# Token phase: statistics, normalisation, bf16 splitting of q and k, mask transposes and the FFN output projection reordered across the engines' steps

A Trainium2 kernel in raw Bass, reviewed for correctness before it was run.

## The reference

~~~python
import numpy as np
import jax
import jax.numpy as jnp
def _softmax(x, axis=-1):
    return jax.nn.softmax(x, axis=axis)
def _gelu(x):
    return jax.nn.gelu(x, approximate=True)
def _silu(x):
    return jax.nn.silu(x)
def _sigmoid(x):
    return jax.nn.sigmoid(x)
def _layernorm(x, axis=-1, eps=1e-05):
    m = jnp.mean(x, axis=axis, keepdims=True)
    v = jnp.var(x, axis=axis, keepdims=True)
    return (x - m) / jnp.sqrt(v + eps)
def _scatter_add(tgt, idx, src, axis=0):
    return tgt.at[idx].add(src)
def _segment_sum(src, seg, n):
    return jax.ops.segment_sum(src, seg, n)
kernel_name = 'mk_prb_d1_jaxref_r8_773d7e'
def setup_inputs(seed: int=0):
    np.random.seed(seed)
    _w = jnp.asarray
    def _L0_attn_setup():
        import jax, jax.numpy as jnp
        import numpy as np
        import math
        N_HEADS = 16
        DIM = 128
        B, S = (2, 256)
        def _split_heads(x, n_heads):
            b, s, d = x.shape
            dh = d // n_heads
            return x.reshape(b, s, n_heads, dh).transpose(0, 2, 1, 3)
        key = jax.random.key(seed)
        ks = jax.random.split(key, 9)
        std = 0.02
        inp = {'query': jax.random.normal(ks[0], (B, S, DIM), dtype=jnp.float32), 'mask': jnp.ones((B, S), dtype=jnp.int64), 'q_w': jax.random.normal(ks[1], (DIM, DIM), dtype=jnp.float32) * std, 'q_b': jnp.zeros((DIM,), dtype=jnp.float32), 'k_w': jax.random.normal(ks[2], (DIM, DIM), dtype=jnp.float32) * std, 'k_b': jnp.zeros((DIM,), dtype=jnp.float32), 'v_w': jax.random.normal(ks[3], (DIM, DIM), dtype=jnp.float32) * std, 'v_b': jnp.zeros((DIM,), dtype=jnp.float32), 'out_w': jax.random.normal(ks[4], (DIM, DIM), dtype=jnp.float32) * std, 'out_b': jnp.zeros((DIM,), dtype=jnp.float32)}
        return inp
    _L0_attn_in = _L0_attn_setup()
    def _L0_ffn_setup():
        import jax, jax.numpy as jnp
        import numpy as np
        B, S, D_MODEL, D_FF, E, R, TOP_K = (4, 256, 128, 512, 8, 16, 2)
        key = jax.random.key(seed)
        ks = jax.random.split(key, 9)
        sd = 1.0 / np.sqrt(D_MODEL)
        return {'hidden_states': jax.random.normal(ks[0], (B, S, D_MODEL), jnp.float32), 'wi': jax.random.normal(ks[1], (D_FF, D_MODEL), jnp.float32) * sd, 'bi': jax.random.normal(ks[2], (D_FF,), jnp.float32) * 0.01, 'wo': jax.random.normal(ks[3], (D_MODEL, D_FF), jnp.float32) * (1.0 / np.sqrt(D_FF)), 'bo': jax.random.normal(ks[4], (D_MODEL,), jnp.float32) * 0.01, 'lora_A': jax.random.normal(ks[5], (E, R, D_MODEL), jnp.float32) * sd, 'lora_B': jax.random.normal(ks[6], (E, D_FF, R), jnp.float32) * 0.02, 'gate_w': jax.random.normal(ks[7], (E, D_MODEL), jnp.float32) * sd, 'gate_b': jax.random.normal(ks[8], (E,), jnp.float32) * 0.01}
    _L0_ffn_in = _L0_ffn_setup()
    _d = {'L0_attn_query': _L0_attn_in['query'], 'L0_attn_mask': _L0_attn_in['mask'], 'L0_attn_q_w': _L0_attn_in['q_w'], 'L0_attn_q_b': _L0_attn_in['q_b'], 'L0_attn_k_w': _L0_attn_in['k_w'], 'L0_attn_k_b': _L0_attn_in['k_b'], 'L0_attn_v_w': _L0_attn_in['v_w'], 'L0_attn_v_b': _L0_attn_in['v_b'], 'L0_attn_out_w': _L0_attn_in['out_w'], 'L0_attn_out_b': _L0_attn_in['out_b'], 'L0_ffn_wi': _L0_ffn_in['wi'], 'L0_ffn_bi': _L0_ffn_in['bi'], 'L0_ffn_wo': _L0_ffn_in['wo'], 'L0_ffn_bo': _L0_ffn_in['bo'], 'L0_ffn_lora_A': _L0_ffn_in['lora_A'], 'L0_ffn_lora_B': _L0_ffn_in['lora_B'], 'L0_ffn_gate_w': _L0_ffn_in['gate_w'], 'L0_ffn_gate_b': _L0_ffn_in['gate_b']}
    _x0 = _d['L0_attn_query']
    _d['L0_attn_query'] = jax.random.normal(jax.random.fold_in(jax.random.key(seed), 1), (2, 2048, 128), dtype=_x0.dtype)
    del _x0
    return _d
def reference(L0_attn_query, L0_attn_mask, L0_attn_q_w, L0_attn_q_b, L0_attn_k_w, L0_attn_k_b, L0_attn_v_w, L0_attn_v_b, L0_attn_out_w, L0_attn_out_b, L0_ffn_wi, L0_ffn_bi, L0_ffn_wo, L0_ffn_bo, L0_ffn_lora_A, L0_ffn_lora_B, L0_ffn_gate_w, L0_ffn_gate_b):
    def _L0_attn_ref(query, mask, q_w, q_b, k_w, k_b, v_w, v_b, out_w, out_b):
        import jax, jax.numpy as jnp
        import numpy as np
        import math
        N_HEADS = 16
        DIM = 128
        B, S = (2, 256)
        def _split_heads(x, n_heads):
            b, s, d = x.shape
            dh = d // n_heads
            return x.reshape(b, s, n_heads, dh).transpose(0, 2, 1, 3)
        b, s, d = query.shape
        h = N_HEADS
        dh = d // h
        scale = math.sqrt(dh)
        q = _split_heads(query @ q_w.T + q_b, h) / scale
        k = _split_heads(query @ k_w.T + k_b, h)
        v = _split_heads(query @ v_w.T + v_b, h)
        scores = jnp.einsum('bhqd,bhkd->bhqk', q, k)
        attn = jax.nn.softmax(scores.astype(jnp.float32), axis=-1).astype(query.dtype)
        ctx = jnp.einsum('bhqk,bhkd->bhqd', attn, v)
        ctx = ctx.transpose(0, 2, 1, 3).reshape(b, s, d)
        out = ctx @ out_w.T + out_b
        return out
    def _L0_ffn_ref(hidden_states, wi, bi, wo, bo, lora_A, lora_B, gate_w, gate_b):
        import jax, jax.numpy as jnp
        import numpy as np
        B, S, D_MODEL, D_FF, E, R, TOP_K = (4, 256, 128, 512, 8, 16, 2)
        logits = jnp.einsum('bsd,ed->bse', hidden_states, gate_w) + gate_b
        scores = jax.nn.softmax(logits, axis=-1)
        top_v, top_i = jax.lax.top_k(scores, TOP_K)
        val_sum = top_v.sum(axis=-1)
        out = jnp.zeros_like(hidden_states)
        for e in range(E):
            count = (top_i == e).sum(axis=-1).astype(hidden_states.dtype)
            gate = count * val_sum
            inter = jnp.einsum('bsd,fd->bsf', hidden_states, wi) + bi + jnp.einsum('bsr,fr->bsf', jnp.einsum('bsd,rd->bsr', hidden_states, lora_A[e]), lora_B[e])
            h = jax.nn.relu(inter)
            expert_out = jnp.einsum('bsf,df->bsd', h, wo) + bo
            out = out + gate[..., None] * expert_out
        return out
    x = L0_attn_query
    xn = _layernorm(x, axis=-1)
    x = x + _L0_attn_ref(xn, L0_attn_mask, L0_attn_q_w, L0_attn_q_b, L0_attn_k_w, L0_attn_k_b, L0_attn_v_w, L0_attn_v_b, L0_attn_out_w, L0_attn_out_b) + _L0_ffn_ref(xn, L0_ffn_wi, L0_ffn_bi, L0_ffn_wo, L0_ffn_bo, L0_ffn_lora_A, L0_ffn_lora_B, L0_ffn_gate_w, L0_ffn_gate_b)
    return x
_drawn_inputs = setup_inputs
def setup_inputs(seed=0):
    import zlib
    import numpy as np
    out = dict(_drawn_inputs(seed))
    spreads = {'L0_attn_q_b': (0.0, 0.8),
     'L0_attn_k_b': (0.0, 0.8),
     'L0_attn_v_b': (0.0, 0.466),
     'L0_attn_out_b': (0.0, 0.1)}
    factors = {'L0_attn_q_w': 8.0,
     'L0_attn_k_w': 8.0,
     'L0_attn_v_w': 8.0,
     'L0_attn_out_w': 3.511,
     'L0_ffn_bi': 8.0,
     'L0_ffn_bo': 6.355,
     'L0_ffn_gate_b': 8.0}
    for name, (base, spread) in spreads.items():
        noise = np.random.default_rng([zlib.crc32(name.encode()), seed]).standard_normal(out[name].shape)
        drawn = base * np.exp(spread * noise) if base else spread * noise
        out[name] = jnp.asarray(drawn.astype(out[name].dtype))
    for name, factor in factors.items():
        out[name] = (out[name] * factor).astype(out[name].dtype)
    return out
~~~

## The kernel before

This version passed the check below.

~~~python
from contextlib import ExitStack
import concourse.bass as bass
from concourse import mybir
F32 = mybir.dt.float32
BF16 = mybir.dt.bfloat16
ALU = mybir.AluOpType
ACT = mybir.ActivationFunctionType
AX = mybir.AxisListType
P = 128
D = 128
H = 16
DH = D // H
B = 2
S = 2048
T = B * S
E, R = 8, 16
F = 512
FC = F // P
G = 512
GT = G // P
NG = T // G
EPS = 1e-5
SCALE = float(DH) ** -0.5
NPART = 3
Q_PART = (0, 0, 0, 1, 1, 2)
K_PART = (0, 1, 2, 0, 1, 0)
NSLOT = len(Q_PART)
DOTS = NSLOT * DH
HG = 4
NHG = H // HG
QC = S // G
NCH = B * NHG * QC
KT = S // P
KC = S // G
TILES = KT * HG
MAXOPS = 2 * KT
LEAD = 7
VW = DH + 1
W3 = D + E + E * R
LINKS = 21
class Chain:
    def __init__(self, engine, sem):
        self.engine, self.sem, self.base, self.n = engine, sem, 0, 0
    def link(self, ins):
        self.n += 1
        ins.then_inc(self.sem, 1)
        self.engine.wait_ge(self.sem, self.base + self.n)
def tokens_block(nc, io, keep):
    with ExitStack() as ctx:
        sb = lambda name, shape, dt=F32: ctx.enter_context(nc.sbuf_tensor(name, shape, dt))
        ps = lambda name, shape: ctx.enter_context(nc.psum_tensor(name, shape, F32))
        sem = lambda name: ctx.enter_context(nc.semaphore(name))
        x, ident, v_aug, y_tok = keep["x"], keep["ident"], keep["v_aug"], keep["y_tok"]
        wq, wk = sb("wq", [P, D]), sb("wk", [P, D])
        w3 = sb("w3", [P, W3])
        wi, lora_b, wo = sb("wi", [P, F]), sb("lora_b", [P, F]), sb("wo", [P, FC, D])
        qb, kb, qbs, bi = sb("qb", [P, 1]), sb("kb", [P, 1]), sb("qbs", [P, 1]), sb("bi", [P, FC])
        vb_row, gb_row, bo_row, ob_row = sb("vb_row", [P, D]), sb("gb_row", [P, E]), sb("bo_row", [P, D]), sb("ob_row", [P, D])
        bo2_row, rank_w = sb("bo2_row", [P, D]), sb("rank_w", [P, E])
        stats, mv, rstd = sb("stats", [P, GT, 6]), sb("mv", [P, GT, 2]), sb("rstd", [P, GT])
        var_eps, eps, minus_half = sb("var_eps", [P, GT]), sb("eps", [P, GT]), sb("minus_half", [P, GT])
        xn = sb("xn", [P, GT, D])
        xnT = [sb(f"xnT{i}", [P, G]) for i in range(2)]
        qk32, rest = sb("qk32", [P, 2, G]), sb("rest", [P, 2, G])
        parts = sb("parts", [P, 2, NPART, G], BF16)
        raw = sb("raw", [P, GT, W3])
        lg, ex, sc, sc2, eq = (sb(n, [P, GT, E]) for n in ("lg", "ex", "sc", "sc2", "eq"))
        mask = [sb(f"mask{s}", [P, GT, E]) for s in range(2)]
        mx, sm, m1, m2, wmax = (sb(n, [P, GT]) for n in ("mx", "sm", "m1", "m2", "wmax"))
        vs = [sb(f"vs{i}", [P, GT]) for i in range(2)]
        am = [sb(f"am{s}", [P, GT, E * R]) for s in range(2)]
        amT = [[sb(f"amT{i}{s}", [P, G]) for s in range(2)] for i in range(2)]
        xob = [sb(f"xob{i}", [P, GT, D]) for i in range(2)]
        hs = [[sb(f"hs{f}{s}", [P, G]) for s in range(2)] for f in range(2)]
        hT = sb("hT", [P, FC, G])
        y1, y2 = sb("y1", [P, GT, D]), sb("y2", [P, GT, D])
        psA = ps("psA", [P, G])
        psQK = ps("psQK", [P, 2, G])
        psV = ps("psV", [P, 2, G])
        psZ = ps("psZ", [P, 2, G])
        psY = ps("psY", [P, GT, D])
        x_first, x_rest, w_loaded, consts = sem("x_first"), sem("x_rest"), sem("w_loaded"), sem("consts")
        stats_ready, rstd_ready, xn_ready = sem("stats_ready"), sem("rstd_ready"), sem("xn_ready")
        xnT_turned, xnT_ready, qk_ps = sem("xnT_turned"), sem("xnT_ready"), sem("qk_ps")
        qk32_ready, hi_ready, rest_ready, mid_ready, parts_ready = (
            sem("qk32_ready"), sem("hi_ready"), sem("rest_ready"), sem("mid_ready"), sem("parts_ready"))
        parts_stored = sem("parts_stored")
        vga_ps, raw_copied, lg_ready, ex_ready, masks_ready = (
            sem("vga_ps"), sem("raw_copied"), sem("lg_ready"), sem("ex_ready"), sem("masks_ready"))
        v_kept, xob_ready, am_ready, amT_turned, amT_ready = (
            sem("v_kept"), sem("xob_ready"), sem("am_ready"), sem("amT_turned"), sem("amT_ready"))
        z_ready, z_read, h_added, y_ps, y_done = sem("z_ready"), sem("z_read"), sem("h_added"), sem("y_ps"), sem("y_done")
        dve_link, pool_link = sem("dve_link"), sem("pool_link")
        passed = sem("passed")
        NW = 15
        NCONST = 7 + E
        def hidden(part):
            if part > FC:
                return []
            pieces = [(part, 0)] * (part < FC) + [(part - 1, 1)] * (part > 0)
            return [(f, s, ORDER.index((f, s)) + 1) for f, s in pieces]
        ORDER = [(0, 0)] + [x for f in range(1, FC) for x in ((f, 0), (f - 1, 1))] + [(FC - 1, 1)]
        def schedule(project, experts, masked):
            def step(g, par, first=False, last=False):
                for part in range(FC):
                    if not first:
                        experts(part, g - 1, 1 - par)
                    project(part, g, par, first, last)
                if not first:
                    experts(FC, g - 1, 1 - par)
                if not first:
                    experts(FC + 1, g - 1, 1 - par)
                masked(g, par, first, last)
            return step
        def run(engine, step, experts, before_loop=None, per_pair=0, chain=None):
            step(0, 0, first=True)
            base = chain.n if chain else 0
            with engine.Fori(0, (NG - 2) // 2) as i:
                if chain:
                    chain.base, chain.n = i * per_pair + base, 0
                step(2 * i + 1, 1)
                step(2 * i + 2, 0)
            if chain:
                assert chain.n == per_pair, chain.n
                chain.base, chain.n = base + per_pair * ((NG - 2) // 2), 0
            step(NG - 1, 1, last=True)
            for part in range(FC + 2):
                experts(part, NG - 1, 1)
        block = ctx.enter_context(nc.Block())
        @block.sync
        def _(sp):
            sp.dma_start(x[:, 0:GT, :], io["x"][:, 0:GT, :]).then_inc(x_first, 16)
            for dst, src in ((wq, io["q_wT"]), (wk, io["k_wT"]), (w3[:, 0:D], io["v_wT"]), (w3[:, D:D + E], io["gate_wT"]),
                             (w3[:, D + E:W3], io["lora_AT"]), (qb, io["q_b"]), (kb, io["k_b"])):
                sp.dma_start(dst if isinstance(dst, bass.AP) else dst[:], src).then_inc(w_loaded, 16)
            sp.dma_start(vb_row[:], io["v_b"].partition_broadcast(P)).then_inc(w_loaded, 16)
            sp.dma_start(gb_row[:], io["gate_b"].partition_broadcast(P)).then_inc(w_loaded, 16)
            sp.dma_start(bo_row[:], io["bo"].partition_broadcast(P)).then_inc(w_loaded, 16)
            sp.dma_start(ob_row[:], io["out_b"].partition_broadcast(P)).then_inc(w_loaded, 16)
            sp.dma_start(x[:, GT:, :], io["x"][:, GT:, :]).then_inc(x_rest, 16)
            sp.dma_start(wi[:], io["wiT"]).then_inc(w_loaded, 16)
            sp.dma_start(bi[:], io["bi"]).then_inc(w_loaded, 16)
            sp.dma_start(lora_b[:], io["lora_BT"]).then_inc(w_loaded, 16)
            sp.dma_start(wo[:], io["woT"]).then_inc(w_loaded, 16)
            with sp.Fori(0, NG) as g:
                sp.wait_ge(parts_ready, g + 1)
                sp.sem_inc(passed, 1)
                for qk in range(2):
                    dst = io["scratch"][qk, :, bass.ds(g // QC, 1), :, bass.ds(g % QC * G, G)]
                    sp.dma_start(dst.rearrange("s b c t -> c (b s) t"), parts[:, qk, :, :]).then_inc(parts_stored, 16)
            sp.wait_ge(parts_stored, 32 * NG)
        @block.gpsimd
        def _(pool):
            pool.memset(ident[:], 0.0).then_inc(consts, 1)
            pool.wait_ge(consts, 1)
            pool.affine_select(out=ident[:], in_=ident[:], compare_op=ALU.not_equal, fill=1.0, base=0,
                               pattern=[[-1, P]], channel_multiplier=1).then_inc(consts, 1)
            pool.memset(v_aug[:, :, :, DH:VW], 1.0).then_inc(consts, 1)
            pool.memset(minus_half[:], -0.5).then_inc(consts, 1)
            pool.memset(eps[:], EPS).then_inc(consts, 1)
            for e in range(E):
                pool.memset(rank_w[:, e:e + 1], float(E - e)).then_inc(consts, 1)
            pool.wait_ge(w_loaded, 16 * NW)
            pool.tensor_scalar(bo2_row[:], bo_row[:], 2.0, None, ALU.mult).then_inc(consts, 1)
            pool.tensor_scalar(qbs[:], qb[:], SCALE, None, ALU.mult).then_inc(consts, 1)
            def norm(g):
                pool.wait_ge(stats_ready, g + 1)
                pool.tensor_tensor(var_eps[:], mv[:, :, 1], eps[:], ALU.add).then_inc(pool_link, 1)
                pool.wait_ge(pool_link, g + 1)
                pool.tensor_tensor(rstd[:], var_eps[:], minus_half[:], ALU.pow).then_inc(rstd_ready, 1)
            def project(part, g, par, first, last):
                if part != 0:
                    return
                if first:
                    pool.wait_ge(x_first, 16)
                else:
                    pool.wait_ge(x_rest, 16)
                    pool.wait_ge(y_done, g)
                xg = x[:, bass.ds(g * GT, GT), :]
                pool.tensor_tensor(xob[par][:], xg, ob_row[:].unsqueeze(1).broadcast_to([P, GT, D]),
                                   ALU.add).then_inc(xob_ready, 1)
                if not last:
                    norm(g + 1)
                pool.wait_ge(raw_copied, 4 * g + 4)
                vdst = v_aug[:, bass.ds(g // QC * NHG, NHG), bass.ds(g % QC * GT * HG, GT * HG), 0:DH]
                for j in range(GT):
                    pool.tensor_tensor(vdst[:, :, j * HG:(j + 1) * HG, :],
                                       raw[:, j, 0:D].rearrange("p (u h d) -> p u h d", u=NHG, d=DH),
                                       vb_row[:].rearrange("p (u h d) -> p u h d", u=NHG, d=DH),
                                       ALU.add).then_inc(v_kept, 1)
            def experts(part, g, par):
                pass
            def masked(g, par, first, last):
                pass
            pool.wait_ge(consts, NCONST)
            norm(0)
            run(pool, schedule(project, experts, masked), experts)
        @block.vector
        def _(dve):
            chain = Chain(dve, dve_link)
            link = chain.link
            bc = lambda a, n=E: a.unsqueeze(2).broadcast_to([P, GT, n])
            def norm(g, first=False):
                if first:
                    dve.wait_ge(x_first, 16)
                else:
                    dve.wait_ge(x_rest, 16)
                    dve.wait_ge(xnT_turned, g)
                for j in range(GT):
                    ins = dve.bn_stats(stats[:, j, :], x[:, bass.ds(g * GT + j, 1), :].rearrange("p a d -> p (a d)"))
                link(ins)
                dve.sem_inc(passed, 1)
                for j in range(GT):
                    ins = dve.bn_aggr(mv[:, j, :], stats[:, j, :])
                ins.then_inc(stats_ready, 1)
                dve.wait_ge(rstd_ready, g + 1)
                for j in range(GT):
                    ins = dve.tensor_scalar(xn[:, j, :], x[:, bass.ds(g * GT + j, 1), :].rearrange("p a d -> p (a d)"),
                                            mv[:, j, 0:1], rstd[:, j:j + 1], ALU.subtract, ALU.mult)
                ins.then_inc(xn_ready, 1)
            def between(g):
                if not (isinstance(g, int) and g >= NG - 1):
                    norm(g + 1)
                if not (isinstance(g, int) and g >= NG):
                    dve.wait_ge(mid_ready, g + 1)
                    dve.tensor_tensor(parts[:, :, 2, :], rest[:], parts[:, :, 1, :], ALU.subtract).then_inc(parts_ready, 1)
            ranks = rank_w[:].unsqueeze(1).broadcast_to([P, GT, E])
            def choose(src, best):
                link(dve.tensor_reduce(best[:], src[:], AX.X, ALU.max))
                link(dve.tensor_tensor(eq[:], src[:], bc(best[:]), ALU.is_equal))
                link(dve.tensor_tensor(eq[:], eq[:], ranks, ALU.mult))
                link(dve.tensor_reduce(wmax[:], eq[:], AX.X, ALU.max))
            def project(part, g, par, first, last):
                if part == 1:
                    dve.wait_ge(raw_copied, 4 * g + 4)
                    if first:
                        dve.wait_ge(consts, NCONST)
                    link(dve.tensor_tensor(lg[:], raw[:, :, D:D + E], gb_row[:].unsqueeze(1).broadcast_to([P, GT, E]), ALU.add))
                    link(dve.tensor_reduce(mx[:], lg[:], AX.X, ALU.max))
                    dve.tensor_tensor(lg[:], lg[:], bc(mx[:]), ALU.subtract).then_inc(lg_ready, 1)
                elif part == 2:
                    dve.wait_ge(ex_ready, g + 1)
                    link(dve.tensor_reduce(sm[:], ex[:], AX.X, ALU.add))
                    link(dve.reciprocal(sm[:], sm[:]))
                    link(dve.tensor_tensor(sc[:], ex[:], bc(sm[:]), ALU.mult))
                    choose(sc, m1)
                    link(dve.tensor_tensor(mask[0][:], eq[:], bc(wmax[:]), ALU.is_equal))
                    link(dve.scalar_tensor_tensor(out=sc2[:], in0=mask[0][:], scalar=-2.0, in1=sc[:],
                                                  op0=ALU.mult, op1=ALU.add))
                    choose(sc2, m2)
                    link(dve.tensor_tensor(vs[par][:], m1[:], m2[:], ALU.add))
                    link(dve.tensor_tensor(eq[:], eq[:], bc(wmax[:]), ALU.is_equal))
                    link(dve.tensor_tensor(mask[1][:], eq[:], mask[0][:], ALU.subtract))
                    if not first:
                        dve.wait_ge(amT_turned, g)
                    for s in range(2):
                        am_op = dve.tensor_tensor(am[s][:].rearrange("p j (e r) -> p j e r", r=R),
                                                  raw[:, :, D + E:W3].rearrange("p j (e r) -> p j e r", r=R),
                                                  mask[s][:].unsqueeze(3).broadcast_to([P, GT, E, R]), ALU.mult)
                    am_op.then_inc(am_ready, 1)
                elif part == 3:
                    dve.wait_ge(hi_ready, g + 1)
                    dve.tensor_tensor(rest[:], qk32[:], parts[:, :, 0, :], ALU.subtract).then_inc(rest_ready, 1)
            def experts(part, g, par):
                for f, s, n in hidden(part):
                    if s == 1:
                        dve.wait_ge(z_read, 8 * g + n + 2)
                        dve.tensor_tensor(hT[:, f, :], hs[f % 2][0][:], hs[f % 2][1][:], ALU.add).then_inc(h_added, 1)
                if part == FC:
                    between(g + 1)
                if part <= FC:
                    return
                dve.wait_ge(y_ps, g + 1)
                link(dve.tensor_tensor(y1[:], psY[:], bo2_row[:].unsqueeze(1).broadcast_to([P, GT, D]), ALU.add))
                link(dve.tensor_tensor(y2[:], y1[:], vs[par][:].unsqueeze(2).broadcast_to([P, GT, D]), ALU.mult))
                dve.wait_ge(xob_ready, g + 1)
                dve.tensor_tensor(y_tok[:, bass.ds(g * GT, GT), :], y2[:], xob[par][:], ALU.add).then_inc(y_done, 1)
            def masked(g, par, first, last):
                if first:
                    between(0)
            dve.sem_inc(h_added, 2)
            dve.sem_inc(y_done, 1)
            norm(0, first=True)
            run(dve, schedule(project, experts, masked), experts, per_pair=2 * LINKS, chain=chain)
        @block.scalar
        def _(act):
            def project(part, g, par, first, last):
                if part == 0:
                    act.wait_ge(xnT_turned, g + 1)
                    if first:
                        act.wait_ge(consts, NCONST)
                        act.wait_ge(w_loaded, 16 * NW)
                    act.copy(xnT[par][:], psA[:]).then_inc(xnT_ready, 1)
                elif part == 1:
                    if not first:
                        act.wait_ge(v_kept, 4 * g)
                        act.wait_ge(am_ready, g)
                    for j in range(GT):
                        act.wait_ge(vga_ps, 4 * g + j + 1)
                        act.copy(raw[:, j, :], psV[:, j % 2, 0:W3]).then_inc(raw_copied, 1)
                elif part == 2:
                    act.wait_ge(lg_ready, g + 1)
                    act.activation(ex[:], lg[:], ACT.Exp).then_inc(ex_ready, 1)
                    act.wait_ge(qk_ps, g + 1)
                    if not first:
                        act.wait_ge(parts_ready, g)
                    act.activation(qk32[:, 0, :], psQK[:, 0, :], ACT.Identity, bias=qbs[:, 0:1], scale=SCALE)
                    act.activation(qk32[:, 1, :], psQK[:, 1, :], ACT.Identity, bias=kb[:, 0:1]).then_inc(qk32_ready, 1)
                    act.wait_ge(qk32_ready, g + 1)
                    if not first:
                        act.wait_ge(parts_stored, 32 * g)
                    act.copy(parts[:, :, 0, :], qk32[:]).then_inc(hi_ready, 1)
                else:
                    act.wait_ge(rest_ready, g + 1)
                    act.copy(parts[:, :, 1, :], rest[:]).then_inc(mid_ready, 1)
            def experts(part, g, par):
                for f, s, n in hidden(part):
                    act.wait_ge(h_added, 4 * g + f + 1)
                    act.wait_ge(z_ready, 8 * g + n)
                    act.activation(hs[f % 2][s][:], psZ[:, f % 2, :], ACT.Relu, bias=bi[:, f:f + 1]).then_inc(z_read, 1)
            def masked(g, par, first, last):
                for s in range(2):
                    act.wait_ge(amT_turned, g + 1)
                    ins = act.copy(amT[par][s][:], psV[:, s, :])
                ins.then_inc(amT_ready, 1)
            act.sem_inc(z_read, 2)
            run(act, schedule(project, experts, masked), experts)
        @block.tensor
        def _(pe):
            def turn_x(g, first):
                pe.wait_ge(xn_ready, g + 1)
                if first:
                    pe.wait_ge(consts, NCONST)
                    pe.wait_ge(w_loaded, 16 * NW)
                else:
                    pe.wait_ge(xnT_ready, g)
                for j in range(GT):
                    mm = pe.transpose(psA[:, j * P:(j + 1) * P], xn[:, j, :], ident[:])
                mm.then_inc(xnT_turned, 1)
            def project(part, g, par, first, last):
                if part == 0:
                    turn_x(g, first)
                elif part == 1:
                    pe.wait_ge(xnT_ready, g + 1)
                    for j in range(GT):
                        if j < 2:
                            if not first:
                                pe.wait_ge(amT_ready, g)
                        else:
                            pe.wait_ge(raw_copied, 4 * g + j - 1)
                        pe.matmul(psV[:, j % 2, 0:W3], xnT[par][:, j * P:(j + 1) * P], w3[:],
                                  start=True, stop=True).then_inc(vga_ps, 1)
                elif part == 2:
                    if not first:
                        pe.wait_ge(hi_ready, g)
                    pe.matmul(psQK[:, 0, :], wq[:], xnT[par][:], start=True, stop=True)
                    pe.matmul(psQK[:, 1, :], wk[:], xnT[par][:], start=True, stop=True).then_inc(qk_ps, 1)
            def experts(part, g, par):
                if part == 0:
                    pe.wait_ge(amT_ready, g + 1)
                for f, s, n in hidden(part):
                    before = ORDER.index((f, 0)) + 1 if s else (ORDER.index((f - 2, 1)) + 1 if f >= 2 else f - 1)
                    pe.wait_ge(z_read, 8 * g + before + 2)
                    z, fs = psZ[:, f % 2, :], slice(f * P, (f + 1) * P)
                    if s == 0:
                        pe.matmul(z, wi[:, fs], xnT[par][:], start=True, stop=False, skip_group_check=True)
                    pe.matmul(z, lora_b[:, fs], amT[par][s][:], start=False, stop=(s == 1),
                              skip_group_check=True).then_inc(z_ready, 1)
                if part <= FC:
                    return
                pe.wait_ge(h_added, 4 * g + 4 + 2)
                for j in range(GT):
                    for f in range(FC):
                        mm = pe.matmul(psY[:, j, :], hT[:, f, j * P:(j + 1) * P], wo[:, f, :],
                                       start=(f == 0), stop=(f == FC - 1))
                mm.then_inc(y_ps, 1)
            def masked(g, par, first, last):
                pe.wait_ge(am_ready, g + 1)
                pe.wait_ge(raw_copied, 4 * g + 4)
                for s in range(2):
                    for j in range(GT):
                        mm = pe.transpose(psV[:, s, j * P:(j + 1) * P], am[s][:, j, :], ident[:])
                mm.then_inc(amT_turned, 1)
            run(pe, schedule(project, experts, masked), experts)
def attention_block(nc, io, keep):
    with ExitStack() as ctx:
        sb = lambda name, shape, dt=F32: ctx.enter_context(nc.sbuf_tensor(name, shape, dt))
        ps = lambda name, shape: ctx.enter_context(nc.psum_tensor(name, shape, F32))
        sem = lambda name: ctx.enter_context(nc.semaphore(name))
        ident, v_aug, ctx_tok = keep["ident"], keep["v_aug"], keep["ctx_tok"]
        kM, kE = ([sb(f"{n}{i}", [P, 2, S], BF16) for i in range(2)] for n in ("kM", "kE"))
        qM, qE = ([sb(f"{n}{i}", [P, 2, 2, G], BF16) for i in range(2)] for n in ("qM", "qE"))
        v = [sb(f"v{i}", [P, TILES * VW]) for i in range(2)]
        probs = sb("probs", [P, 2, HG, G])
        pmax = sb("pmax", [P, 2, 2, GT, KC])
        negmax = sb("negmax", [P, P])
        m_rest = sb("m_rest", [4 * GT, 2, P])
        m_parts = sb("m_parts", [4 * GT, NPART, P], BF16)
        acc_sb = sb("acc_sb", [P, G])
        rden = sb("rden", [P, GT * HG])
        psE = ps("psE", [P, 2, G])
        psM = ps("psM", [P, 2, 2, G])
        psO = ps("psO", [P, G])
        psT = ps("psT", [P, GT, P])
        ones_set = sem("ones_set")
        m_loaded = [sem("m_loaded0"), sem("m_loaded1")]
        e_loaded, rows_loaded = sem("e_loaded"), sem("rows_loaded")
        scores_ready, exp_done, pv_done = sem("scores_ready"), sem("exp_done"), sem("pv_done")
        m_ready, m_done = sem("m_ready"), sem("m_done")
        negmax_ready, negmax_turned, rows_ready, rows_step = (
            sem("negmax_ready"), sem("negmax_turned"), sem("rows_ready"), sem("rows_step"))
        acc_saved, ctx_turned, rden_ready, ctx_done = sem("acc_saved"), sem("ctx_turned"), sem("rden_ready"), sem("ctx_done")
        neg_set, passed = sem("neg_set"), sem("passed")
        NLOAD = 2 * 2 * NSLOT
        NCOPY = 5
        TURN = KT - LEAD + 2
        def chunk_steps(c, par, step, maxima=2, exp_chunk=True, last=False):
            for p in range(1, KT + 1):
                cc, kt, cpar = (c, p, par) if p < KT else (c + 1, 0, 1 - par)
                m = p - 1 + LEAD
                mx = (c + 1, m, 1 - par) if m < KT else (c + 2, m - KT, par)
                if maxima < (1 if m < KT else 2):
                    mx = None
                with_scores = (exp_chunk or p == KT) and not (last and p == KT)
                step(c, par, cc, kt, cpar, with_scores, mx, exp_chunk, p == TURN and maxima >= 1, maxima)
        def all_chunks(engine, step):
            for g in range(LEAD):
                step(-1, 1, -1, -1, 1, False, (0, g, 0), False, False, 2)
            chunk_steps(-1, 1, step, exp_chunk=False)
            with engine.Fori(0, (NCH - 2) // 2) as i:
                chunk_steps(2 * i, 0, step)
                chunk_steps(2 * i + 1, 1, step)
            chunk_steps(NCH - 2, 0, step, maxima=1)
            chunk_steps(NCH - 1, 1, step, maxima=0, last=True)
        block = ctx.enter_context(nc.Block())
        @block.sync
        def _(sp):
            def load_m(c, par):
                unit, qc = c // QC, c % QC
                for sc, dst, which, cols in ((io["scratch"][0], qM, Q_PART, G), (io["scratch"][1], kM, K_PART, S)):
                    for slot in range(NSLOT):
                        src = sc[which[slot]].rearrange("b (u j k d) t -> (b u) k d j t", u=NHG, j=2, k=2)
                        for jj in range(2):
                            part = src[bass.ds(unit, 1), jj, :, :, bass.ds(qc * G, G) if cols == G else slice(0, S)]
                            r = 64 * jj + DH * slot
                            sp.dma_start(dst[par][r:r + DH, jj, :, :] if cols == G else dst[par][r:r + DH, :, :], part.rearrange("a d j t -> (a d) j t")).then_inc(m_loaded[par], 16)
            def copy_e(c, par):
                for jj in range(2):
                    rows = slice(64 * jj, 64 * jj + DOTS)
                    sp.dma_start(kE[par][rows, :, :], kM[par][rows, :, :]).then_inc(e_loaded, 16)
                    sp.dma_start(qE[par][rows, jj, :, :], qM[par][rows, jj, :, :]).then_inc(e_loaded, 16)
                sp.dma_start(v[par][:], v_aug[:, bass.ds(c // QC, 1), :, :].rearrange("p u n w -> p (u n w)")).then_inc(e_loaded, 16)
            def load_rows(par):
                for jj in range(2):
                    for n in range(NPART):
                        r = 64 * jj + DOTS + n
                        sp.dma_start(qE[par][r:r + 1, jj, :, :].rearrange("p j (t q) -> p (j t) q", q=P),
                                     m_parts[2 * GT * jj:2 * GT * (jj + 1), n, :]).then_inc(rows_loaded, 16)
            def chunk(c, par, load=True):
                sp.wait_ge(scores_ready, TILES * c + 1)
                sp.sem_inc(passed, 1)
                sp.wait_ge(pv_done, KT * c + 2)
                sp.sem_inc(passed, 1)
                copy_e(c + 1, 1 - par)
                sp.wait_ge(rows_ready, c + 2)
                load_rows(1 - par)
                if load:
                    sp.wait_ge(e_loaded, 16 * NCOPY * (c + 2))
                    sp.sem_inc(passed, 1)
                    sp.wait_ge(m_ready, MAXOPS * (c + 2))
                    sp.sem_inc(passed, 1)
                    load_m((c + 3) % NCH, 1 - par)
            sp.wait_ge(ones_set, 2)
            load_m(0, 0)
            load_m(1, 1)
            sp.wait_ge(m_loaded[0], 16 * NLOAD)
            copy_e(0, 0)
            sp.wait_ge(rows_ready, 1)
            load_rows(0)
            sp.wait_ge(e_loaded, 16 * NCOPY)
            sp.wait_ge(m_ready, MAXOPS)
            load_m(2, 0)
            with sp.Fori(0, (NCH - 2) // 2) as i:
                chunk(2 * i, 0)
                chunk(2 * i + 1, 1)
            chunk(NCH - 2, 0, load=False)
            sp.wait_ge(m_loaded[0], 16 * NLOAD * (NCH // 2 + 1))
        @block.gpsimd
        def _(pool):
            for t in kM + kE:
                ins = pool.memset(t[:], 1.0)
            ins.then_inc(ones_set, 1)
            pool.wait_ge(ones_set, 1)
            for t in qM + qE:
                ins = pool.memset(t[:], 0.0)
            ins.then_inc(ones_set, 1)
        @block.tensor
        def _(pe):
            def max_scores(mc, mg, mpar, h, jj):
                op = MAXOPS * mc + 2 * mg + h
                n = 2 * mg + h
                j2, qt, kc = n // (GT * KC), n // KC % GT, n % KC
                if n == 0 and jj == 0:
                    pe.wait_ge(m_loaded[mpar], (mc // 2 + 1) * (16 * NLOAD))
                if jj == 0:
                    pe.wait_ge(m_done, op + 1)
                mm = pe.matmul(psM[:, h, jj, :], qM[mpar][:, jj, j2, qt * P:(qt + 1) * P],
                               kM[mpar][:, j2, kc * G:(kc + 1) * G], start=True, stop=True)
                if jj == 1:
                    mm.then_inc(m_ready, 1)
            def scores(cc, kt, cpar, j2, jj):
                if kt == 0 and j2 == 0 and jj == 0:
                    pe.wait_ge(e_loaded, (cc + 1) * (16 * NCOPY))
                    pe.wait_ge(rows_loaded, (cc + 1) * (16 * 2 * NPART))
                pe.wait_ge(exp_done, TILES * cc + HG * kt + 2 * j2 + jj + 1)
                pe.matmul(psE[:, jj, :], kE[cpar][:, j2, kt * P:(kt + 1) * P], qE[cpar][:, jj, j2, :],
                          start=True, stop=True).then_inc(scores_ready, 1)
            def products(c, kt, par):
                if kt == 0:
                    pe.wait_ge(acc_saved, c + 1)
                pe.wait_ge(exp_done, TILES * c + HG * (kt + 1) + 2)
                for g in range(HG):
                    mm = pe.matmul(psO[32 * g:32 * g + VW, :], v[par][:, (HG * kt + g) * VW:(HG * kt + g + 1) * VW],
                                   probs[:, kt % 2, g, :], start=(kt == 0), stop=(kt == KT - 1))
                mm.then_inc(pv_done, 1)
            def step(c, par, cc, kt, cpar, with_scores, mx, exp_chunk, turn, maxima):
                for j2 in range(2):
                    for jj in range(2):
                        if with_scores:
                            scores(cc, kt, cpar, j2, jj)
                    if j2 == 0 and exp_chunk:
                        products(c, (kt - 1) % KT, par)
                if mx:
                    for h in range(2):
                        for jj in range(2):
                            max_scores(*mx, h, jj)
                if turn:
                    pe.wait_ge(negmax_ready, c + 2)
                    if exp_chunk:
                        pe.wait_ge(ctx_done, c + 1)
                    pe.transpose(psT[:, 0, :], negmax[:], ident[:]).then_inc(negmax_turned, 1)
                if exp_chunk and kt == 0:
                    pe.wait_ge(acc_saved, c + 2)
                    if maxima >= 1:
                        pe.wait_ge(rows_ready, c + 2)
                    else:
                        pe.wait_ge(ctx_done, c + 1)
                    for j in range(GT):
                        tr = pe.transpose(psT[:, j, :], acc_sb[:, j * P:(j + 1) * P], ident[:])
                    tr.then_inc(ctx_turned, 1)
            pe.sem_inc(pv_done, 2)
            pe.sem_inc(ctx_turned, 1)
            all_chunks(pe, step)
        @block.scalar
        def _(act):
            def step(c, par, cc, kt, cpar, with_scores, mx, exp_chunk, turn, maxima):
                for j2 in range(2):
                    if with_scores:
                        if j2 == 0:
                            act.wait_ge(pv_done, KT * cc + kt + 1)
                        for jj in range(2):
                            n = TILES * cc + HG * kt + 2 * j2 + jj
                            act.wait_ge(scores_ready, n + 1)
                            act.activation(probs[:, kt % 2, 2 * j2 + jj, :], psE[:, jj, :], ACT.Exp).then_inc(exp_done, 1)
                    if j2 == 0 and kt == 0 and exp_chunk:
                        act.wait_ge(pv_done, KT * (c + 1) + 2)
                        act.wait_ge(ctx_turned, c + 1)
                        act.copy(acc_sb[:], psO[:]).then_inc(acc_saved, 1)
            act.sem_inc(exp_done, 2)
            all_chunks(act, step)
        @block.vector
        def _(dve):
            def step(c, par, cc, kt, cpar, with_scores, mx, exp_chunk, turn, maxima):
                for h in range(2):
                    if not mx:
                        break
                    mc, mg, mpar = mx
                    n = 2 * mg + h
                    j2, qt, kc = n // (GT * KC), n // KC % GT, n % KC
                    dve.wait_ge(m_ready, MAXOPS * mc + n + 1)
                    if n == 0 and (exp_chunk or mc == 1):
                        dve.wait_ge(negmax_ready, mc)
                    dve.tensor_reduce(pmax[:, :, j2, qt, kc], psM[:, h, :, :], AX.X, ALU.max).then_inc(m_done, 1)
                if mx and mx[1] == KT - 1:
                    mc = mx[0]
                    dve.wait_ge(m_done, MAXOPS * (mc + 1) + 2)
                    if exp_chunk:
                        dve.wait_ge(negmax_turned, mc)
                    dve.tensor_reduce(negmax[:, 0:4 * GT].rearrange("p (a b) -> p a b", b=GT),
                                      pmax[:].rearrange("p i j t k -> p (i j) t k"), AX.X, ALU.max,
                                      negate=True).then_inc(negmax_ready, 1)
                if turn:
                    m, rows = c + 1, slice(0, 4 * GT)
                    dve.wait_ge(negmax_turned, m + 1)
                    if exp_chunk:
                        dve.wait_ge(rows_loaded, m * (16 * 2 * NPART))
                    dve.tensor_copy(m_parts[:, 0, :], psT[rows, 0, :]).then_inc(rows_step, 1)
                    dve.wait_ge(rows_step, 3 * m + 1)
                    dve.tensor_tensor(m_rest[:, 0, :], psT[rows, 0, :], m_parts[:, 0, :], ALU.subtract).then_inc(rows_step, 1)
                    dve.wait_ge(rows_step, 3 * m + 2)
                    dve.tensor_copy(m_parts[:, 1, :], m_rest[:, 0, :]).then_inc(rows_step, 1)
                    dve.wait_ge(rows_step, 3 * m + 3)
                    dve.tensor_tensor(m_parts[:, 2, :], m_rest[:, 0, :], m_parts[:, 1, :], ALU.subtract).then_inc(rows_ready, 1)
                if exp_chunk and kt == 0:
                    turned = psT[:].rearrange("p j (g w) -> p (j g) w", g=HG)
                    dve.wait_ge(ctx_turned, c + 2)
                    dve.reciprocal(rden[:].unsqueeze(2), turned[:, :, DH:VW]).then_inc(rden_ready, 1)
                    dve.wait_ge(rden_ready, c + 1)
                    dst = ctx_tok[:, bass.ds(c // QC, 1), bass.ds(c % QC * GT, GT), :]
                    dve.tensor_tensor(dst.rearrange("p u j (g d) -> p (u j) g d", g=HG),
                                      psT[:].rearrange("p j (g w) -> p j g w", g=HG)[:, :, :, 0:DH],
                                      rden[:].rearrange("p (j g) -> p j g", g=HG).unsqueeze(3).broadcast_to([P, GT, HG, DH]),
                                      ALU.mult).then_inc(ctx_done, 1)
            dve.memset(psO[:], 0.0).then_inc(acc_saved, 1)
            dve.memset(negmax[:], 0.0).then_inc(neg_set, 1)
            dve.wait_ge(neg_set, 1)
            dve.sem_inc(m_done, 2)
            dve.sem_inc(ctx_done, 1)
            all_chunks(dve, step)
def output_block(nc, io, keep):
    with ExitStack() as ctx:
        sb = lambda name, shape: ctx.enter_context(nc.sbuf_tensor(name, shape, F32))
        ps = lambda name, shape: ctx.enter_context(nc.psum_tensor(name, shape, F32))
        sem = lambda name: ctx.enter_context(nc.semaphore(name))
        ident, ctx_tok, y_tok = keep["ident"], keep["ctx_tok"], keep["y_tok"]
        out_w = sb("out_w", [P, D])
        ctx_g = [sb(f"ctx_g{i}", [P, GT, D]) for i in range(2)]
        ctxT = [sb(f"ctxT{i}", [P, G]) for i in range(2)]
        res = sb("res", [P, T // P, D])
        psC, psW = ps("psC", [P, 2, G]), ps("psW", [P, 2, GT, D])
        w_loaded, gathered, turned, copied, projected, added, stored = (
            sem(n) for n in ("w_loaded", "gathered", "turned", "copied", "projected", "added", "stored"))
        block = ctx.enter_context(nc.Block())
        @block.sync
        def _(sp):
            sp.dma_start(out_w[:], io["out_wT"]).then_inc(w_loaded, 16)
            for g in range(NG):
                sp.wait_ge(added, g + 1)
                sp.dma_start(io["out"][:, g * GT:(g + 1) * GT, :], res[:, g * GT:(g + 1) * GT, :]).then_inc(stored, 16)
            sp.wait_ge(stored, 16 * NG)
        @block.gpsimd
        def _(pool):
            for g in range(NG):
                if g >= 2:
                    pool.wait_ge(turned, g - 1)
                b, qc = g // QC, g % QC
                src = ctx_tok[:, b * NHG:(b + 1) * NHG, qc * GT:(qc + 1) * GT, :].rearrange("p u j e -> p j u e")
                pool.tensor_copy(ctx_g[g % 2][:].rearrange("p j (u e) -> p j u e", u=NHG), src).then_inc(gathered, 1)
        @block.tensor
        def _(pe):
            def project(g):
                pe.wait_ge(copied, g + 1)
                if g >= 2:
                    pe.wait_ge(added, g - 1)
                for j in range(GT):
                    mm = pe.matmul(psW[:, g % 2, j, :], ctxT[g % 2][:, j * P:(j + 1) * P], out_w[:], start=True, stop=True)
                mm.then_inc(projected, 1)
            pe.wait_ge(w_loaded, 16)
            for g in range(NG):
                pe.wait_ge(gathered, g + 1)
                if g >= 2:
                    pe.wait_ge(copied, g - 1)
                for j in range(GT):
                    tr = pe.transpose(psC[:, g % 2, j * P:(j + 1) * P], ctx_g[g % 2][:, j, :], ident[:])
                tr.then_inc(turned, 1)
                if g >= 1:
                    project(g - 1)
            project(NG - 1)
        @block.scalar
        def _(act):
            for g in range(NG):
                act.wait_ge(turned, g + 1)
                if g >= 2:
                    act.wait_ge(projected, g - 1)
                act.copy(ctxT[g % 2][:], psC[:, g % 2, :]).then_inc(copied, 1)
        @block.vector
        def _(dve):
            for g in range(NG):
                dve.wait_ge(projected, g + 1)
                dve.tensor_tensor(res[:, g * GT:(g + 1) * GT, :], psW[:, g % 2, :, :],
                                  y_tok[:, g * GT:(g + 1) * GT, :], ALU.add).then_inc(added, 1)
def build(nc, io):
    with ExitStack() as ctx:
        sb = lambda name, shape: ctx.enter_context(nc.sbuf_tensor(name, shape, F32))
        keep = {
            "ident": sb("ident", [P, P]),
            "y_tok": sb("y_tok", [P, T // P, D]),
            "ctx_tok": sb("ctx_tok", [P, B * NHG, QC * GT, HG * DH]),
        }
        with ExitStack() as inner:
            isb = lambda name, shape: inner.enter_context(nc.sbuf_tensor(name, shape, F32))
            keep["v_aug"] = isb("v_aug", [P, B * NHG, TILES, VW])
            with nc.sbuf_tensor("x", [P, T // P, D], F32) as x:
                keep["x"] = x
                tokens_block(nc, io, keep)
            attention_block(nc, io, keep)
        output_block(nc, io, keep)
def kernel(L0_attn_query, L0_attn_mask, L0_attn_q_w, L0_attn_q_b, L0_attn_k_w, L0_attn_k_b, L0_attn_v_w, L0_attn_v_b,
           L0_attn_out_w, L0_attn_out_b, L0_ffn_wi, L0_ffn_bi, L0_ffn_wo, L0_ffn_bo, L0_ffn_lora_A, L0_ffn_lora_B,
           L0_ffn_gate_w, L0_ffn_gate_b):
    import numpy as np
    import concourse.bacc as bacc
    from concourse.bass_utils import run_bass_kernel_spmd
    c = np.ascontiguousarray
    lay = {
        "x": c(np.asarray(L0_attn_query)),
        "q_wT": c(np.asarray(L0_attn_q_w).T), "k_wT": c(np.asarray(L0_attn_k_w).T),
        "v_wT": c(np.asarray(L0_attn_v_w).T), "out_wT": c(np.asarray(L0_attn_out_w).T),
        "q_b": c(L0_attn_q_b), "k_b": c(L0_attn_k_b), "v_b": c(L0_attn_v_b), "out_b": c(L0_attn_out_b),
        "gate_wT": c(np.asarray(L0_ffn_gate_w).T), "gate_b": c(L0_ffn_gate_b),
        "wiT": c(np.asarray(L0_ffn_wi).T), "bi": c(np.asarray(L0_ffn_bi).reshape(FC, P).T), "woT": c(np.asarray(L0_ffn_wo).T), "bo": c(L0_ffn_bo),
        "lora_AT": c(np.asarray(L0_ffn_lora_A).reshape(E * R, D).T),
        "lora_BT": c(np.asarray(L0_ffn_lora_B).transpose(0, 2, 1).reshape(E * R, F)),
    }
    nc = bacc.Bacc("TRN2", target_bir_lowering=False, num_devices=1)
    io = {n: nc.dram_tensor(f"in_{n}", a.shape, F32, kind="ExternalInput").ap() for n, a in lay.items()}
    out = nc.dram_tensor("out", (B, S, D), F32, kind="ExternalOutput").ap()
    io["x"] = io["x"].rearrange("b (n p) d -> p (b n) d", p=P)
    io["out"] = out.rearrange("b (n p) d -> p (b n) d", p=P)
    io["woT"] = io["woT"].rearrange("(f p) d -> p f d", p=P)
    io["q_b"] = io["q_b"].unsqueeze(1)
    io["k_b"] = io["k_b"].unsqueeze(1)
    io["scratch"] = nc.dram_tensor("qk_parts", (2, NPART, B, D, S), BF16, kind="Internal").ap()
    build(nc, io)
    r = run_bass_kernel_spmd(nc, [{f"in_{n}": a for n, a in lay.items()}], core_ids=[0])
    return r.results[0]["out"]
~~~

## The change

The token phase runs four engines through one shared step, and the change moves work to points where its inputs are already there. Layer-norm statistics for the next group are taken while the softmax exponent is pending. Normalisation follows later in the step, once GpSimd has had time to produce `rstd`, and the remaining bf16 splitting goes into `masked`, which now precedes the last expert part. The output projection into `psY` is split by hidden chunk: chunks 0 and 1 are multiplied in as soon as their `hT` slices exist, and chunks 2 and 3 after the mask transposes, so TensorE no longer waits for the whole hidden layer.

~~~diff
--- before.py
+++ after.py
@@ -107,11 +107,11 @@
                         experts(part, g - 1, 1 - par)
                     project(part, g, par, first, last)
                 if not first:
                     experts(FC, g - 1, 1 - par)
+                masked(g, par, first, last)
                 if not first:
                     experts(FC + 1, g - 1, 1 - par)
-                masked(g, par, first, last)
             return step
         def run(engine, step, experts, before_loop=None, per_pair=0, chain=None):
             step(0, 0, first=True)
             base = chain.n if chain else 0
@@ -199,9 +199,9 @@
         def _(dve):
             chain = Chain(dve, dve_link)
             link = chain.link
             bc = lambda a, n=E: a.unsqueeze(2).broadcast_to([P, GT, n])
-            def norm(g, first=False):
+            def statistics(g, first=False):
                 if first:
                     dve.wait_ge(x_first, 16)
                 else:
                     dve.wait_ge(x_rest, 16)
@@ -212,19 +212,14 @@
                 dve.sem_inc(passed, 1)
                 for j in range(GT):
                     ins = dve.bn_aggr(mv[:, j, :], stats[:, j, :])
                 ins.then_inc(stats_ready, 1)
+            def normalise(g):
                 dve.wait_ge(rstd_ready, g + 1)
                 for j in range(GT):
                     ins = dve.tensor_scalar(xn[:, j, :], x[:, bass.ds(g * GT + j, 1), :].rearrange("p a d -> p (a d)"),
                                             mv[:, j, 0:1], rstd[:, j:j + 1], ALU.subtract, ALU.mult)
                 ins.then_inc(xn_ready, 1)
-            def between(g):
-                if not (isinstance(g, int) and g >= NG - 1):
-                    norm(g + 1)
-                if not (isinstance(g, int) and g >= NG):
-                    dve.wait_ge(mid_ready, g + 1)
-                    dve.tensor_tensor(parts[:, :, 2, :], rest[:], parts[:, :, 1, :], ALU.subtract).then_inc(parts_ready, 1)
             ranks = rank_w[:].unsqueeze(1).broadcast_to([P, GT, E])
             def choose(src, best):
                 link(dve.tensor_reduce(best[:], src[:], AX.X, ALU.max))
                 link(dve.tensor_tensor(eq[:], src[:], bc(best[:]), ALU.is_equal))
@@ -237,8 +232,10 @@
                         dve.wait_ge(consts, NCONST)
                     link(dve.tensor_tensor(lg[:], raw[:, :, D:D + E], gb_row[:].unsqueeze(1).broadcast_to([P, GT, E]), ALU.add))
                     link(dve.tensor_reduce(mx[:], lg[:], AX.X, ALU.max))
                     dve.tensor_tensor(lg[:], lg[:], bc(mx[:]), ALU.subtract).then_inc(lg_ready, 1)
+                    if not last:
+                        statistics(g + 1)
                 elif part == 2:
                     dve.wait_ge(ex_ready, g + 1)
                     link(dve.tensor_reduce(sm[:], ex[:], AX.X, ALU.add))
                     link(dve.reciprocal(sm[:], sm[:]))
@@ -258,30 +255,31 @@
                                                   raw[:, :, D + E:W3].rearrange("p j (e r) -> p j e r", r=R),
                                                   mask[s][:].unsqueeze(3).broadcast_to([P, GT, E, R]), ALU.mult)
                     am_op.then_inc(am_ready, 1)
                 elif part == 3:
-                    dve.wait_ge(hi_ready, g + 1)
-                    dve.tensor_tensor(rest[:], qk32[:], parts[:, :, 0, :], ALU.subtract).then_inc(rest_ready, 1)
+                    if not last:
+                        normalise(g + 1)
             def experts(part, g, par):
                 for f, s, n in hidden(part):
                     if s == 1:
                         dve.wait_ge(z_read, 8 * g + n + 2)
                         dve.tensor_tensor(hT[:, f, :], hs[f % 2][0][:], hs[f % 2][1][:], ALU.add).then_inc(h_added, 1)
-                if part == FC:
-                    between(g + 1)
                 if part <= FC:
                     return
                 dve.wait_ge(y_ps, g + 1)
                 link(dve.tensor_tensor(y1[:], psY[:], bo2_row[:].unsqueeze(1).broadcast_to([P, GT, D]), ALU.add))
                 link(dve.tensor_tensor(y2[:], y1[:], vs[par][:].unsqueeze(2).broadcast_to([P, GT, D]), ALU.mult))
                 dve.wait_ge(xob_ready, g + 1)
                 dve.tensor_tensor(y_tok[:, bass.ds(g * GT, GT), :], y2[:], xob[par][:], ALU.add).then_inc(y_done, 1)
             def masked(g, par, first, last):
-                if first:
-                    between(0)
+                dve.wait_ge(hi_ready, g + 1)
+                dve.tensor_tensor(rest[:], qk32[:], parts[:, :, 0, :], ALU.subtract).then_inc(rest_ready, 1)
+                dve.wait_ge(mid_ready, g + 1)
+                dve.tensor_tensor(parts[:, :, 2, :], rest[:], parts[:, :, 1, :], ALU.subtract).then_inc(parts_ready, 1)
             dve.sem_inc(h_added, 2)
             dve.sem_inc(y_done, 1)
-            norm(0, first=True)
+            statistics(0, first=True)
+            normalise(0)
             run(dve, schedule(project, experts, masked), experts, per_pair=2 * LINKS, chain=chain)
         @block.scalar
         def _(act):
             def project(part, g, par, first, last):
@@ -305,15 +303,13 @@
                     if not first:
                         act.wait_ge(parts_ready, g)
                     act.activation(qk32[:, 0, :], psQK[:, 0, :], ACT.Identity, bias=qbs[:, 0:1], scale=SCALE)
                     act.activation(qk32[:, 1, :], psQK[:, 1, :], ACT.Identity, bias=kb[:, 0:1]).then_inc(qk32_ready, 1)
+                elif part == 3:
                     act.wait_ge(qk32_ready, g + 1)
                     if not first:
                         act.wait_ge(parts_stored, 32 * g)
                     act.copy(parts[:, :, 0, :], qk32[:]).then_inc(hi_ready, 1)
-                else:
-                    act.wait_ge(rest_ready, g + 1)
-                    act.copy(parts[:, :, 1, :], rest[:]).then_inc(mid_ready, 1)
             def experts(part, g, par):
                 for f, s, n in hidden(part):
                     act.wait_ge(h_added, 4 * g + f + 1)
                     act.wait_ge(z_ready, 8 * g + n)
@@ -322,8 +318,10 @@
                 for s in range(2):
                     act.wait_ge(amT_turned, g + 1)
                     ins = act.copy(amT[par][s][:], psV[:, s, :])
                 ins.then_inc(amT_ready, 1)
+                act.wait_ge(rest_ready, g + 1)
+                act.copy(parts[:, :, 1, :], rest[:]).then_inc(mid_ready, 1)
             act.sem_inc(z_read, 2)
             run(act, schedule(project, experts, masked), experts)
         @block.tensor
         def _(pe):
@@ -365,16 +363,17 @@
                     if s == 0:
                         pe.matmul(z, wi[:, fs], xnT[par][:], start=True, stop=False, skip_group_check=True)
                     pe.matmul(z, lora_b[:, fs], amT[par][s][:], start=False, stop=(s == 1),
                               skip_group_check=True).then_inc(z_ready, 1)
-                if part <= FC:
+                if part < FC:
                     return
-                pe.wait_ge(h_added, 4 * g + 4 + 2)
-                for j in range(GT):
-                    for f in range(FC):
+                for f in range(2) if part == FC else range(2, FC):
+                    pe.wait_ge(h_added, 4 * g + f + 1 + 2)
+                    for j in range(GT):
                         mm = pe.matmul(psY[:, j, :], hT[:, f, j * P:(j + 1) * P], wo[:, f, :],
-                                       start=(f == 0), stop=(f == FC - 1))
-                mm.then_inc(y_ps, 1)
+                                       start=(f == 0), stop=(f == FC - 1), skip_group_check=True)
+                if part > FC:
+                    mm.then_inc(y_ps, 1)
             def masked(g, par, first, last):
                 pe.wait_ge(am_ready, g + 1)
                 pe.wait_ge(raw_copied, 4 * g + 4)
                 for s in range(2):
~~~

## The check

The check is the build for the chip, then a run in the instruction-level simulator with its race detector on. The run must end, and the outputs must be finite and agree with the reference within bounds. The ways it can end:

A. it passes
B. a data race: two accesses to the same memory (SBUF, PSUM or DRAM) that nothing orders, a PSUM bank conflict among them
C. a semaphore race: a wait that different increments can meet, or an increment or clear that is not ordered with a wait and can change what the wait sees
D. deadlock or hang: instructions wait on each other for ever, whether the build finds the cycle, the simulator stops, or the run times out
E. NaN or inf turns up in an output or on the way
F. wrong values: finite, but they differ from the reference by more than the check allows
G. a read of memory that was never written or still holds another tile's data, or an access out of bounds
H. the build refuses the kernel: no space, an operand or instruction that the hardware rules do not allow, or a check of the builder such as low-precision accumulation
I. the chip stops the program with an error

## The review, before the run

**psY accumulation (least trusted).** `psY = ps("psY", [P, GT, D])` is 4 × 128 fp32 per partition, 2 KiB, exactly one bank. The old nest ran `j` outside and `f` inside, so each 128-column group finished before the next `start`. The new nest is `for f in range(2) if part == FC else range(2, FC)` with `j` inside and `start=(f == 0)`. Four groups are therefore open in one bank, each opened by its own start.

The Trainium skill's page "PSUM — Partial Sum Buffer" says a first matmul clears the written-bits of the whole 2 KiB bank over the quadrants it writes, while data stays. A later matmul without the flag adds where the bit is set and overwrites where it is clear.

Tracing f=0:
- j=0 sets the bits of columns 0–127.
- j=1 clears the bank and sets 128–255.
- j=2 clears again and sets 256–383.
- j=3 clears again and leaves only 384–511 set.

Tracing f=1:
- j=0, 1 and 2 find clear bits, overwrite the f=0 product, and set their bits.
- j=3 adds correctly.

Chunks f=2 and f=3 add everywhere. Three of every four token tiles, 3072 of 4096 tokens, lose `hT[:, 0] @ wo[:, 0]`, a quarter of the FFN hidden sum. With hidden values of order 0.7, two selected experts and `vs` around 0.5, the error is some tenths against outputs of order one. The values are finite.

`skip_group_check=True` silences the simulator's check on open groups; it does not change the flags. `psZ` uses the same option safely, because each of its banks gets one start per chunk. `psO` opens its four groups in different quadrants.

**psY and hT reuse.** Safe. The f=0 wait, `4 * g + f + 1 + 2`, matches the initial 2 plus 4g+f+1 adds. That add follows the linked `y1` read of the previous group on VectorE. `hT` is rewritten only after VectorE's `wait_ge(y_ps, g + 1)`.

**Layer norm.**
- `statistics(g + 1)` waits `xnT_turned >= g+1`, so `normalise(g)` has finished with `mv` and `rstd`, and TensorE has read `xn`, before `normalise(g + 1)` writes it.
- GpSimd's `norm(g + 1)` needs `stats_ready >= g+2`, given in `project(1, g)`; `normalise(g + 1)` waits for `rstd_ready` in part 3. There is no cycle.
- `if not last` stops at statistics for group 7, so `x` stays in bounds.

**Link counts.** Each step has 3 in part 1, 16 in part 2 and 2 in the final expert part: 21 = `LINKS`, so the pair assertion sees 42.

**Split of q and k.**
- ScalarE rewrites `qk32` only after `parts_ready >= g`.
- It rewrites `parts[:, :, 0, :]` only after `parts_stored >= 32g`, and that wait also covers slices 1 and 2.
- `rest` is rewritten after `hi_ready >= g+1`, which lies behind `parts_ready >= g`.
- `masked` runs once for each of the 8 groups, so `parts_ready` reaches 8 for the store loop.
- TensorE's `hi_ready >= g` still protects `psQK`.

**Deadlock.**
- In step g, TensorE's `masked` needs `am_ready` from VectorE part 2.
- ScalarE's `masked` needs `amT_turned`, then `rest_ready`.
- VectorE gives `rest` after ScalarE's part 3, and takes `mid_ready` after ScalarE's `masked`.
- VectorE waits for `y_ps` last, and TensorE's chunks 2 and 3 need only `h_added` from parts 3 and 4.
- GpSimd's `y_done >= g` needs group g−2, finished in step g−1.
- The closing expert parts 0 to 5 give the same counts.

**psV, amT, vs, xnT, hs.** `raw_copied` and `amT_ready` guard `psV`. The parity buffers are two steps apart. The `hs` waits are unchanged. All are safe.

**Uninitialised reads and NaN.** The first write to every `psY` column carries `start=True`, and clear bits overwrite, so no unwritten value is read.

Chances: A 7%, B 3%, C 1%, D 2%, E 0.5%, F 84%, G 0.5%, H 1.5%, I 0.5%.

Forecast: F.

## The result

The version gave wrong values.

~~~text
output 0 (2, 2048, 128): relative error 2.386e-01 (under 2e-2 is asked for); farthest at (0, 29, 63): -1.570306658744812 for -5.11724328994751
~~~

## The repair

A later version passed the same check. Against the failing version:

~~~diff
--- before.py
+++ after.py
@@ -370,7 +370,7 @@
                     pe.wait_ge(h_added, 4 * g + f + 1 + 2)
                     for j in range(GT):
                         mm = pe.matmul(psY[:, j, :], hT[:, f, j * P:(j + 1) * P], wo[:, f, :],
-                                       start=(f == 0), stop=(f == FC - 1), skip_group_check=True)
+                                       start=(f == 0 and j == 0), stop=(f == FC - 1), skip_group_check=True)
                 if part > FC:
                     mm.then_inc(y_ps, 1)
             def masked(g, par, first, last):
~~~

## Why

The fault is the new loop order in TensorE's `experts` together with the start flag it kept.

`psY` is declared `ps("psY", [P, GT, D])`: 4 × 128 fp32 values per partition, which is 2 KiB, one PSUM bank. Each of the four slices `psY[:, j, :]` is its own accumulation group over the hidden chunks `f`, and each covers all 128 partitions.

Before the change the nest was `j` outside and `f` inside. One slice received all four chunks before the next slice's start. A later start cleared written-bits of finished slices only, and that does not touch their data.

The change put `f` outside and `j` inside and left `start=(f == 0)`. The four slices now stay open together in one bank, and four starts fall in the first pass. As stated in the Trainium skill's "PSUM — Partial Sum Buffer", a start clears the bits of the whole bank over the quadrants written. A matmul without a start then overwrites where the bit is clear.

The order of events for each group `g` is:

1. In the pass `f=0`, the starts at `j=1`, `j=2` and `j=3` each clear the bits set before them. Only slice 3 keeps its bits.
2. In the pass `f=1`, slices 0, 1 and 2 find clear bits. The chunk-1 product replaces the chunk-0 product, and the bits become set. Slice 3 adds.
3. In the passes `f=2` and `f=3`, every slice adds.

Slices 0 to 2 therefore lack `hT[:, 0, ...]` times `wo[:, 0, :]`. Every matmul ran and every value is finite, so nothing showed until the comparison with the reference. The checker's farthest point, (0, 29, 63), is token 29 of batch 0. Under `"b (n p) d -> p (b n) d"` that is group 0, `j=0`, one of the three damaged slices.

The repair changes one expression, to `start=(f == 0 and j == 0)`. The single start at `j=0` clears the whole bank, including bits left by the previous group. Slices 1 to 3 then find clear bits at `f=0` and overwrite old contents, which also sets their bits. From `f=1` on, all four slices add. This works because the slices use disjoint columns.

It is a cure and does not merely quiet the check. `skip_group_check=True` stands in both the failing and the passing version, so it neither caused the wrong values nor removed them.

The other edits stand unchanged in the passing version and have nothing to do with the failure. These are `statistics` and `normalise`, the bf16 split in `masked`, the new place of `masked`, and the per-chunk `h_added` waits.

The run gives one error figure and one point. It does not show that slice 3 was right, nor how many tokens were off. The count of 3072 of 4096 tokens follows from the arithmetic and was not run as a measurement.

## On a chip

The fault would do the same harm on a chip. The skill page on PSUM reports, as measured on trn2, that a second start in the same bank and quadrants makes the first open group's next matmul overwrite its partial sum, with no error raised; no chip run is shown here.

## The review in hindsight

The review named the cause and the outcome. The deciding step was to size `psY` at "exactly one bank" and then follow the written-bits through the four starts of the `f=0` pass. That showed slices 0 to 2 being overwritten at `f=1`. The one-line repair touches exactly those starts.

It also did not accept `skip_group_check=True` as a sign that the order was safe, noting that it "does not change the flags". The comparisons with `psZ` (one start per chunk in a bank) and `psO` (four groups in different quadrants) separated the sound uses of shared banks from the unsound one.

The size estimate was rough: "some tenths against outputs of order one" fits the relative error of 2.386e-01, but the two values at the farthest point differ by about 3.5. The choice of letter needed the error to be well above rounding, not its exact size.

## What to carry to other kernels

When an accumulation loop is interchanged, list which groups are now open at the same time and which bank and quadrants each one occupies. Where groups on disjoint columns of one bank are open at once in the same quadrants, check that no start after the first falls there while any of them is open. Check also that the first matmul issued there carries the start and writes every quadrant the groups use, so that the first matmuls of the others find clear bits and overwrite. A flag that skips the simulator's group check leaves the hardware's bit rules in force, so trace the bits by hand wherever it appears.
